# A change to a kernel

A Trainium2 kernel in raw Bass. Each change is traced through the code before it is run; then its result is given, and at the end why.

## The inputs

From the reference program:

~~~python
kernel_name = 'mk_adj_preln_d4_adj_256_7150a2'
~~~

The reference program's inputs, by name, type and shape:

~~~text
x: float32 [32, 512, 256]
adj: int32 [512, 512]
L0_gnn_W: float32 [256, 256]
L0_gnn_a: float32 [4, 128]
L1_gnn_mlp1_w: float32 [256, 512]
L1_gnn_mlp1_b: float32 [512]
L1_gnn_mlp2_w: float32 [512, 256]
L1_gnn_mlp2_b: float32 [256]
L1_gnn_W_fc: float32 [512, 512]
L1_gnn_a_fc: float32 [1024, 1]
L1_gnn_W_hand: float32 [256, 256]
L1_gnn_a_hand: float32 [512, 1]
L2_gnn_W: float32 [256, 256]
L2_gnn_a: float32 [512, 1]
L3_gnn_W: float32 [256, 256]
L3_gnn_a: float32 [512, 1]
~~~

## The kernel

This version passes the check below. Parts that the changes do not touch are left out, as marked.

~~~python
from contextlib import ExitStack
import concourse.bass as bass
from concourse import mybir
ALU = mybir.AluOpType
ACT = mybir.ActivationFunctionType
F32 = mybir.dt.float32
F32R = mybir.dt.float32r
I32 = mybir.dt.int32
U8 = mybir.dt.uint8
AXX = mybir.AxisListType.X
B, N, F = 32, 512, 256
NBLK = 4
PTILES = 5
TINY = 1e-37
EPS = 1e-5
SHIFT = 30.0
LANES = 3
RINGS = ((0, 1, 2), (3, 4, 5), (6, 7))
XSLOTS = 4
PARTS2 = ("hi", "lo")
SHARED = {
    "stat": (4, 4, 2), "ve": (4,), "rs": (4,), "hn": (4, 4), "hT": (4, 2), "hThi": (4, 2), "hTlo": (4, 2),
    "h": (5, 4), "raw": (5, 4), "sc": (5, 5), "TM": (5,), "E": (5, 3), "row": (8,),
    "P": (8, 4), "hw": (4, 4), "att": (3, 4), "den": (3, 4, 2), "hs": (2, 2), "S": (2,), "Sb": (2,),
}
ONCE = {
    "rowc": (1,), "hw0": (4,), "att0": (4, 4), "den0": (4, 2), "y0": (4,), "e0": (4, 2), "x0": (4, 2),
    "m1": (4,), "m1a": (4,), "o1hi": (4,), "o1lo": (4,), "hs2": (4,), "hw2": (4,), "attf": (8,), "rDf": (4,),
    "ef": (8, 2), "mf": (8,), "ef2": (8,), "zf": (8,), "zT": (4,), "o2": (4,), "o2hi": (4,), "o2lo": (4,),
    "m2": (2,), "m2a": (2,), "o3hi": (2,), "o3lo": (2,), "r3": (2,), "r3c": (2,),
    "yh": (4,), "yh2": (4,), "eh": (4,), "mh": (4,), "eh2": (4,), "gh": (4,), "xh": (4, 2),
    "e2": (4, 2), "x2": (4, 2), "y3": (4,), "x3": (4, 2),
}
USES = (
    [("hT0", k, "hTlo", (0, k)) for k in range(2)] + [("h0", i, "raw", (0, i)) for i in range(4)]
    + [("TM0", 0, "sc", (0, 1)), ("row", 0, "P", (0, 3))]
    + [u for h in range(4) for u in (
        ([("row", h + 1, "P", (h + 1, 3))] if h < 3 else []) + [("att0", h, "y0", (h,))])]
    + [("hT1", k, "hTlo", (1, k)) for k in range(2)] + [("m1", i, "m1a", (i,)) for i in range(4)]
    + [("h1", i, "raw", (1, i)) for i in range(4)]
    + [("TM1", 0, "sc", (1, 1)), ("hs2", 0, "hw2", (0,)), ("row", 4, "rowc", (0,))]
    + [("hs2", i, "hw2", (i,)) for i in range(1, 4)]
    + [("attf", q, "ef", (q, 1)) for q in range(8)] + [("zT", k, "o2", (k,)) for k in range(4)]
    + [("m2", 0, "m2a", (0,)), ("m2", 1, "m2a", (1,)), ("S", 0, "Sb", (0,))]
    + [("r3", i, "r3c", (i,)) for i in range(2)]
    + [("h2", i, "raw", (2, i)) for i in range(4)] + [("TM2", 0, "sc", (2, 1)), ("row", 5, "P", (5, 3))]
    + [("att0b", i, "yh", (i,)) for i in range(4)]
    + [("hT2", k, "hTlo", (2, k)) for k in range(2)] + [("h3", i, "raw", (3, i)) for i in range(4)]
    + [("TM3", 0, "sc", (3, 1)), ("row", 6, "P", (6, 3))] + [("att1b", i, "e2", (i, 1)) for i in range(4)]
    + [("hT3", k, "hTlo", (3, k)) for k in range(2)] + [("S", 1, "Sb", (1,))]
    + [("h4", i, "raw", (4, i)) for i in range(4)]
    + [("TM4", 0, "sc", (4, 1)), ("row", 7, "P", (7, 3))] + [("att2b", i, "y3", (i,)) for i in range(4)]
)
USE_AT = {(name, i): n for n, (name, i, _, _) in enumerate(USES)}
TURNS = {
    "pe": (
        "ww22112111100w11www1w1w01011220022www0ww22121021w121122w2120121w20w01110ww1ww1102www210102020w20w11w"
        "0w20120101121w10w20w001101w1w211122w212w121121w1"),
    "dve": (
        "ww2w1w22111w122w21www102w2wwww0002w22ww2w2w22w0ww02w121w222w21w2210ww10w21www2w00022022ww00210022222"
        "001ww0211w221w10w1112ww2221w110w1221w1200211w1w0110w20w0w1121w11212210w120000011w122w00w22w0001w02w1"
        "w022w111122222"),
    "act": (
        "222211221211122212001211010122100121211220w12212221w222121111w1111122101112ww1122112102121122011w210"
        "11211211211122"),
    "pool": (
        "11w1w1w1222"),
}
def in_turns(batch, turns, loading):
    going, loads = {}, loading()
    for t in range(B + LANES):
        for c in turns:
            if c == "w":
                next(loads, None)
                continue
            b = t - int(c)
            if 0 <= b < B:
                if b not in going:
                    going[b] = batch(b)
                next(going[b], None)
    for left in [loads] + list(going.values()):
        for _ in left:
            pass
class Waits:
    def __init__(self, e):
        self.e, self.seen = e, {}
    def wait_ge(self, sem, value):
        if value > self.seen.get(sem.name, 0):
            self.seen[sem.name] = value
            self.e.wait_ge(sem, value)
def build(nc, x_d, adj_d, L0_W, L0_a, m1_w, m1_b, m2_w, m2_b, fc_w, fc_a, ha_w, ha_a, L2_W, L2_a, L3_W, L3_a, out_d):
    ctx = ExitStack()
    with ctx:
        def sb(name, shape, dt=F32):
            return ctx.enter_context(nc.sbuf_tensor(name, shape, dt))
        def new_sem(name):
            return ctx.enter_context(nc.semaphore(name))
        bank = [ctx.enter_context(nc.psum_tensor(f"bank{i}", [128, 512], F32)) for i in range(8)]
        identr = sb("identr", [128, 128], F32R)
        ident = identr[:, :].bitcast(F32)
# ... lines 101 to 107 left out
        def weights(name, kb, fo, nq):
            return {"hi": sb(name + "_hi", [128, kb, fo + nq], F32R),
                    "lo": sb(name + "_lo", [128, kb, fo + nq], F32R), "kb": kb, "fo": fo, "nq": nq}
        W0 = weights("w0", 2, 256, 8)
        WM1 = weights("wm1", 2, 512, 0)
        WFC = weights("wfc", 4, 512, 2)
        WM2 = weights("wm2", 4, 256, 0)
        WHA = weights("wha", 2, 256, 2)
        W2 = weights("w2", 2, 256, 2)
        W3 = weights("w3", 2, 256, 2)
        xs = [sb(f"x{i}", [128, NBLK, F]) for i in range(XSLOTS)]
        R = [sb(f"R{s}", [128, PTILES, N]) for s in range(LANES)]
        Z = [sb(f"Z{s}", [128, 2080]) for s in range(LANES)]
        raw = [Z[s][:, 0:1056].rearrange("p (b n) -> p b n", n=264) for s in range(LANES)]
        hns = [Z[s][:, 0:1024].rearrange("p (b n) -> p b n", n=256) for s in range(LANES)]
        ends = [Z[s][:, 1056:2080] for s in range(LANES)]
        hT = [{p: sb(f"hT{s}{p}", [128, 2, N], F32R) for p in PARTS2} for s in range(LANES)]
        hws = [sb(f"hw{s}", [128, NBLK, 514]) for s in range(LANES)]
        hvs = [hws[s][:, :, 0:264].rearrange("p b (h n) -> p b h n", n=66) for s in range(LANES)]
        rowt = [sb(f"rowt{s}", [128, N]) for s in range(LANES)]
        O1 = sb("O1", [128, 4, N])
        oT = {p: sb(f"oT{p}", [128, 4, N], F32R) for p in PARTS2}
        NH = 4
        sm = [{
            "st": sb(f"st{s}", [128, NBLK, 6]), "mv": sb(f"mv{s}", [128, NBLK, 2]),
            "ve": sb(f"ve{s}", [128, NBLK]), "rs": sb(f"rs{s}", [128, NBLK]),
            "tm": sb(f"tm{s}", [128, NH]),
            "T": sb(f"T{s}", [128, NH]), "A": sb(f"A{s}", [128, 3, NH, NBLK]),
            "E": sb(f"E{s}", [128, 3, NH, NBLK]),
            "D": sb(f"D{s}", [128, NH, NBLK]), "rD": sb(f"rD{s}", [128, NH, NBLK]),
            "hs": sb(f"hs{s}", [128, 2]), "hsr": sb(f"hsr{s}", [128, 2, 2], F32R),
# ... lines 139 to 142 left out
        xin = [new_sem(f"xin{i}") for i in range(XSLOTS)]
        xout = [new_sem(f"xout{i}") for i in range(XSLOTS)]
# ... lines 145 to 148 left out
        s_mrow, s_mT, s_mTe, s_mask = (new_sem(n) for n in ("mrow", "mT", "mTe", "mask"))
        def up(kind, b):
            return sems[kind][b % LANES if kind in SHARED else 0]
        def at(kind, b, *i):
            shape = SHARED[kind] if kind in SHARED else ONCE[kind]
            n = b // LANES if kind in SHARED else b
            for k, size in zip(i, shape, strict=True):
                n = n * size + k
            return up(kind, b), n + 1
        def f32(ap):
            return ap.bitcast(F32)
        def bank_no(b, name, i=0):
            ring = RINGS[b % LANES]
            return ring[(b // LANES * len(USES) + USE_AT[name, i]) % len(ring)]
        def bank_of(b, name, i=0):
            return bank[bank_no(b, name, i)]
        def freed(b, name, i=0):
            ring = RINGS[b % LANES]
            n = b // LANES * len(USES) + USE_AT[name, i] - len(ring)
            if n < 0:
                return (s_wAl, 24) if b % LANES == 2 else (s_id, 1)
            _, _, kind, k = USES[n % len(USES)]
            return at(kind, n // len(USES) * LANES + b % LANES, *k)
        x_v = x_d.rearrange("n (p b) f -> n p b f", b=NBLK)
        o_v = out_d.rearrange("n (p b) f -> n p b f", b=NBLK)
# ... lines 174 to 179 left out
        LOADS = [(W0, L0_W, "heads", (0,)), (WM1, m1_w, None, (0,)), (WFC, fc_w, fc_a, (0, 1)), (WM2, m2_w, None, (0,)),
                 (WHA, ha_w, ha_a, (0,)), (W2, L2_W, L2_a, (0,)), (W3, L3_W, L3_a, (0,))]
        KB = [w["kb"] for w, _, _, _ in LOADS]
        K_BEFORE = [sum(KB[:n]) for n in range(8)]
        QK_BEFORE = [sum(w["kb"] for w, _, a, _ in LOADS[:n] if a is not None) for n in range(8)]
        Q_BEFORE = [sum(1 for _, _, a, _ in LOADS[:n] if a is not None) for n in range(8)]
        AL_BEFORE = [sum(8 if isinstance(a, str) else 2 for _, _, a, _ in LOADS[:n] if a is not None) for n in range(8)]
        def wl_count(n, c):
            return sum(1 for _, _, _, cs in LOADS[:n + 1] if c in cs) + (1 if n > 0 else 0)
        def stage(n):
            w, _, _, cs = LOADS[n]
            per = 1024 // w["fo"]
            return [halves[k // per].rearrange("p a n -> p (a n)")[:, k % per * w["fo"]:(k % per + 1) * w["fo"]]
                    for k in range(w["kb"])]
        def sync_loads(e, w):
            for n, (wt, w_d, a_d, cs) in enumerate(LOADS):
                fo, kb = wt["fo"], wt["kb"]
                per = 1024 // fo
                wv = w_d.rearrange("(k p) n -> p k n", p=128)
                for c in cs:
                    k0, k1 = c * per, min(kb, (c + 1) * per)
                    if n == 0:
                        w.wait_ge(s_id, 1)
                    elif n == 1:
                        w.wait_ge(s_mT, 16)
                    else:
                        w.wait_ge(s_wlo, K_BEFORE[n])
                        w.wait_ge(s_wT, QK_BEFORE[n])
                    dst = halves[c].rearrange("p a n -> p (a n)")[:, 0:(k1 - k0) * fo].rearrange("p (k n) -> p k n", n=fo)
                    e.dma_start(dst, wv[:, k0:k1, :]).then_inc(s_wl[c], 16)
                if a_d is not None:
                    w.wait_ge(s_az, Q_BEFORE[n] + 1)
                    if isinstance(a_d, str):
                        for h in range(4):
                            for t in range(2):
                                p0 = (h % 2) * 64
                                e.dma_start(a_st[p0:p0 + 64, h // 2, t * 4 + h:t * 4 + h + 1],
                                            L0_a[h, t * 64:(t + 1) * 64].rearrange("(p o) -> p o", o=1),
                                            allow_slow_non_contiguous=True).then_inc(s_al, 16)
                    else:
                        ob = fo // 128
                        for t in range(2):
                            e.dma_start(a_st[:, 0:ob, t],
                                        a_d[t * ob * 128:(t + 1) * ob * 128, 0].rearrange("(k p) -> p k", p=128),
                                        allow_slow_non_contiguous=True).then_inc(s_al, 16)
                if n == 0:
                    for half in range(2):
                        if half == 0:
                            w.wait_ge(s_wlo, 2)
                            w.wait_ge(s_wT, 2)
                        e.dma_start(halves[half].bitcast(I32), adj_v[:, 2 * half:2 * half + 2, :]).then_inc(s_wl[half], 16)
                    e.dma_start(b1[:, :], m1_b.rearrange("(k p) -> p k", p=128),
                                allow_slow_non_contiguous=True).then_inc(s_bias, 16)
                    e.dma_start(b2[:, :], m2_b.rearrange("(k p) -> p k", p=128),
                                allow_slow_non_contiguous=True).then_inc(s_bias, 16)
# ... lines 235 to 262 left out
        def scalar_load(e, w, n):
            wt, _, _, cs = LOADS[n]
            tiles = stage(n)
            for c in cs:
                w.wait_ge(s_wl[c], 16 * wl_count(n, c))
            for k in range(wt["kb"]):
                e.copy(wt["hi"][:, k, 0:wt["fo"]], tiles[k]).then_inc(s_whi)
            yield
# ... lines 271 to 341 left out
        def mm3(e, out, a, c, first, last, group=True):
            for q, (u, v) in enumerate(((a[0], c[0]), (a[0], c[1]), (a[1], c[0]))):
                i = e.matmul(out, u, v, start=first and q == 0, stop=last and q == 2, skip_group_check=not group)
            return i
        def tensor_batch(e, w, b):
            s = b % LANES
            m, hw, hv, P, hn = sm[s], hws[s], hvs[s], R[s], hns[s]
            def turn(l):
                w.wait_ge(s_id, 1)
                for k in range(2):
                    w.wait_ge(*freed(b, f"hT{l}", k))
                    bk = bank_of(b, f"hT{l}", k)
                    for n in range(NBLK):
                        w.wait_ge(*at("hn", b, l, n))
                        i = e.transpose(bk[:, n * 128:(n + 1) * 128], hn[:, n, k * 128:(k + 1) * 128], ident[:, :])
                    i.then_inc(up("hT", b))
                    yield
            def project(l, src, wt, f0, ready):
                n = 256 + wt["nq"]
                for i in range(NBLK):
                    w.wait_ge(*freed(b, f"h{l}", i))
                    bk = bank_of(b, f"h{l}", i)
                    cols = slice(i * 128, (i + 1) * 128)
                    for k in range(wt["kb"]):
                        w.wait_ge(*ready[k])
                        ins = mm3(e, bk[:, 0:n], (src["hi"][:, k, cols], src["lo"][:, k, cols]),
                                  (wt["hi"][:, k, f0:f0 + n], wt["lo"][:, k, f0:f0 + n]), k == 0, k == wt["kb"] - 1)
                    ins.then_inc(up("h", b))
                    yield
            def top(l, nh):
                w.wait_ge(*freed(b, f"TM{l}"))
                w.wait_ge(*at("sc", b, l, 0))
                bk = bank_of(b, f"TM{l}")
                for h in range(nh):
                    i = e.transpose(bk[:, h * 128:(h + 1) * 128], m["tm"][:, h:h + 1].broadcast_to([128, 128]),
                                    ident[:, :])
                i.then_inc(up("TM", b))
                yield
            def row(p, l, h):
                w.wait_ge(*freed(b, "row", p))
                w.wait_ge(*at("E", b, l, 0))
                bk = bank_of(b, "row", p)
                for n in range(NBLK):
                    i = e.transpose(bk[:, n * 128:(n + 1) * 128], m["E"][:, 0, h, n:n + 1].broadcast_to([128, 128]),
                                    ident[:, :])
                i.then_inc(up("row", b))
                yield
            def attend(a, l, p):
                for i in range(NBLK):
                    w.wait_ge(*freed(b, f"att{a}b", i))
                    bk = bank_of(b, f"att{a}b", i)
                    for j in range(NBLK):
                        w.wait_ge(*at("hw", b, l - 1, j))
                        w.wait_ge(*at("P", b, p, j))
                        ins = e.matmul(bk[:, 0:257], P[:, j, i * 128:(i + 1) * 128], hw[:, j, 0:257],
                                       start=(j == 0), stop=(j == NBLK - 1))
                        if j < NBLK - 1 and not i:
                            yield
                    ins.then_inc(up("att", b))
                    yield
            def sums(q, wt):
                w.wait_ge(*at("hs", b, q, 1))
                w.wait_ge(*freed(b, "S", q))
                bk = bank_of(b, "S", q)
                for k in range(2):
                    a = tuple(m["hsr"][:, k, p:p + 1].broadcast_to([128, 128]) for p in range(2))
                    i = mm3(e, bk[:, 0:256], a, (wt["hi"][:, k, 0:256], wt["lo"][:, k, 0:256]), k == 0, k == 1)
                i.then_inc(up("S", b))
                yield
            yield from turn(0)
            w.wait_ge(s_wAl, 4)
            yield from project(0, hT[s], W0, 0, [at("hTlo", b, 0, k) for k in range(2)])
            yield from top(0, 4)
            yield from row(0, 0, 0)
            for h in range(4):
                if h < 3:
                    yield from row(h + 1, 0, h + 1)
                w.wait_ge(*freed(b, "att0", h))
                bk = bank_of(b, "att0", h)
                for j in range(NBLK):
                    w.wait_ge(*at("hw0", b, j))
                    w.wait_ge(*at("P", b, h, j))
                    for i in range(NBLK):
                        ins = e.matmul(bk[:, i * 66:i * 66 + 65], P[:, (4 * h + j) % PTILES, i * 128:(i + 1) * 128],
                                       hv[:, j, h, 0:65], start=(j == 0 and i == 0), stop=(j == NBLK - 1),
                                       skip_group_check=True)
                    ins.then_inc(up("att0", b))
                    yield
            yield from turn(1)
            w.wait_ge(s_wlo, K_BEFORE[2])
            for fo in range(4):
                w.wait_ge(*freed(b, "m1", fo))
                cols = slice(fo * 128, (fo + 1) * 128)
                for k in range(2):
# ... lines 436 to 438 left out
                i.then_inc(up("m1", b))
                yield
            w.wait_ge(s_wAl, 12)
            yield from project(1, oT, WFC, 256, [at("o1lo", b, k) for k in range(4)])
            yield from top(1, 1)
            for n in range(NBLK):
                if n == 1:
                    yield from row(4, 1, 0)
                w.wait_ge(*freed(b, "hs2", n))
                cols = slice(n * 128, (n + 1) * 128)
                for k in range(4):
                    i = mm3(e, bank_of(b, "hs2", n)[:, 0:256], (oT["hi"][:, k, cols], oT["lo"][:, k, cols]),
                            (WFC["hi"][:, k, 0:256], WFC["lo"][:, k, 0:256]), k == 0, k == 3)
                i.then_inc(up("hs2", b))
                yield
            for q in range(8):
                i, c0, n = q // 2, q % 2 * 257, 257 - q % 2
                w.wait_ge(*freed(b, "attf", q))
                for j in range(NBLK):
                    w.wait_ge(*at("P", b, 4, j))
                    w.wait_ge(*at(("hw", "hw2")[q % 2], b, *((0, j) if q % 2 == 0 else (j,))))
                    ins = e.matmul(bank_of(b, "attf", q)[:, 0:n], P[:, j, i * 128:(i + 1) * 128],
                                   hw[:, j, c0:c0 + n], start=(j == 0), stop=(j == NBLK - 1))
# ... lines 462 to 465 left out
            for fo in range(4):
                w.wait_ge(*freed(b, "zT", fo))
                bk = bank_of(b, "zT", fo)
                c0 = (fo * 128 + 256) % 512
# ... lines 470 to 475 left out
            for k in range(4):
                for fo in range(2):
                    if k == 0:
                        w.wait_ge(*freed(b, "m2", fo))
                    cols = slice(fo * 128, (fo + 1) * 128)
                    w.wait_ge(*at("o2lo", b, k))
# ... lines 482 to 487 left out
            for bp in range(2):
                w.wait_ge(*at("m2a", b, 1))
                w.wait_ge(*freed(b, "r3", bp))
                bk = bank_of(b, "r3", bp)
                for bb in range(2):
# ... lines 493 to 495 left out
                                        ident[:, :])
                i.then_inc(up("r3", b))
                yield
            w.wait_ge(s_wAl, 16)
            yield from project(2, hT[s], WHA, 0, [at("o3lo", b, k) for k in range(2)])
            yield from top(2, 1)
            yield from row(5, 2, 0)
            yield from attend(0, 2, 5)
            yield from turn(2)
            w.wait_ge(s_wAl, 20)
            yield from project(3, hT[s], W2, 0, [at("hTlo", b, 2, k) for k in range(2)])
            yield from top(3, 1)
            yield from row(6, 3, 0)
            yield from attend(1, 3, 6)
            yield from turn(3)
            w.wait_ge(s_wAl, 24)
            yield from sums(1, W3)
            yield from project(4, hT[s], W3, 0, [at("hTlo", b, 3, k) for k in range(2)])
            yield from top(4, 1)
            yield from row(7, 4, 0)
            yield from attend(2, 4, 7)
        def stats(e, w, b, l, n):
            m = sm[b % LANES]
            e.bn_stats(m["st"][:, n, :], xs[b % XSLOTS][:, n, :]).then_inc(up("stat", b))
            w.wait_ge(*at("stat", b, l, n, 0))
            e.bn_aggr(m["mv"][:, n, :], m["st"][:, n, :]).then_inc(up("stat", b))
        def variance(e, w, b, l):
            m = sm[b % LANES]
            w.wait_ge(*at("stat", b, l, 3, 1))
            e.tensor_scalar(m["ve"][:, :], m["mv"][:, :, 1], EPS, None, ALU.add).then_inc(up("ve", b))
        def entry(e, w, b):
            if b < B:
                w.wait_ge(xin[b % XSLOTS], 16 * (b // XSLOTS + 1))
            for n in range(NBLK):
                if b < B:
                    stats(e, w, b, 0, n)
                yield
            if b < B:
                variance(e, w, b, 0)
            yield
        def vector_batch(e, w, b):
# ... lines 537 to 539 left out
            def normalize(l):
                w.wait_ge(*at("rs", b, l))
                for n in range(NBLK):
                    e.tensor_scalar(hn[:, n, :], x[:, n, :], m["mv"][:, n, 0:1], m["rs"][:, n:n + 1],
                                    ALU.subtract, ALU.mult).then_inc(up("hn", b))
                    yield
                for k in range(2):
                    w.wait_ge(*at("hThi", b, l, k))
                    e.scalar_tensor_tensor(hT[s]["lo"][:, k, :], bank_of(b, f"hT{l}", k)[:, :], 0.0,
                                           f32(hT[s]["hi"][:, k, :]), ALU.max, ALU.subtract).then_inc(up("hTlo", b))
                    yield
            def scores(l, nh):
                sc = raw[s][:, :, 256:256 + 2 * nh].rearrange("p b q -> p q b")
                w.wait_ge(*at("raw", b, l, 3))
                e.tensor_reduce(m["tm"][:, 0:nh], sc[:, nh:2 * nh, :], AXX, ALU.max).then_inc(up("sc", b))
                yield
                w.wait_ge(*at("TM", b, l))
                v2 = bank_of(b, f"TM{l}")[:, 0:nh * 128].rearrange("p (h n) -> p h n", h=nh)
                e.tensor_reduce(m["T"][:, 0:nh], v2, AXX, ALU.max).then_inc(up("sc", b))
                w.wait_ge(*at("sc", b, l, 1))
                Tb = m["T"][:, 0:nh].rearrange("p (h o) -> p h o", o=1).broadcast_to([128, nh, NBLK])
                e.tensor_tensor(m["A"][:, 1, 0:nh, :], sc[:, 0:nh, :], Tb, ALU.add).then_inc(up("sc", b))
                e.tensor_tensor(m["A"][:, 0, 0:nh, :], sc[:, nh:2 * nh, :], Tb, ALU.subtract).then_inc(up("sc", b))
                w.wait_ge(*at("sc", b, l, 2))
                e.tensor_scalar(m["A"][:, 1, 0:nh, :], m["A"][:, 1, 0:nh, :], 0.0, None, ALU.max).then_inc(up("sc", b))
                yield
            def weigh(p, l, h, mask):
                w.wait_ge(*at("E", b, l, 1))
                w.wait_ge(*at("row", b, p))
                for j in range(NBLK):
                    t = (4 * p + j) % PTILES if p < 4 else j
                    if 4 * p + j >= PTILES and p < 4:
                        w.wait_ge(*at("att0", b, (4 * p + j - PTILES) // 4, (4 * p + j - PTILES) % 4))
                    e.scalar_tensor_tensor(P[:, t, :], bank_of(b, "row", p)[:, :], m["E"][:, 1, h, j:j + 1],
                                           mask[:, j, :], ALU.max, ALU.mult).then_inc(up("P", b))
                    yield
            def divisor(a, i):
                bk = bank_of(b, f"att{a}b", i)
                w.wait_ge(*at("att", b, a, i))
                e.tensor_scalar(m["D"][:, 0, i:i + 1], bk[:, 256:257], TINY, None, ALU.max).then_inc(up("den", b))
                w.wait_ge(*at("den", b, a, i, 0))
                e.reciprocal(m["rD"][:, 0, i:i + 1], m["D"][:, 0, i:i + 1]).then_inc(up("den", b))
                yield
            def split_sums(q):
                e.tensor_copy(m["hsr"][:, :, 0], m["hs"][:, :]).then_inc(up("hs", b))
                w.wait_ge(*at("hs", b, q, 0))
                e.tensor_tensor(m["hsr"][:, :, 1], m["hs"][:, :], f32(m["hsr"][:, :, 0]), ALU.subtract).then_inc(up("hs", b))
                yield
            if b in (1, 2):
# ... lines 589 to 592 left out
            if b >= LANES:
                w.wait_ge(*at("x3", b - LANES, 3, 1))
            yield from normalize(0)
            yield from scores(0, 4)
# ... lines 597 to 600 left out
                e.tensor_tensor(hv[:, n, :, 0:64], rv[:, n], wb, ALU.mult).then_inc(up("hw0", b))
# ... lines 602 to 604 left out
            for h in range(4):
                if h < 3:
                    yield from weigh(h + 1, 0, h + 1, maskT["ne"])
                ov = bank_of(b, "att0", h)[:, 0:264].rearrange("p (i n) -> p i n", n=66)
                w.wait_ge(*at("att0", b, h, 3))
                e.tensor_scalar(m["D"][:, h, :], ov[:, :, 64], TINY, None, ALU.max).then_inc(up("den0", b))
                w.wait_ge(*at("den0", b, h, 0))
                e.reciprocal(m["rD"][:, h, :], m["D"][:, h, :]).then_inc(up("den0", b))
                rb = m["rD"][:, h, :].rearrange("p (i o) -> p i o", o=1).broadcast_to([128, NBLK, 64])
                y = ends[s][:, h % 2 * 512:h % 2 * 512 + 256].rearrange("p (i n) -> p i n", n=64)
                ex = ends[s][:, h % 2 * 512 + 256:h % 2 * 512 + 512].rearrange("p (i n) -> p i n", n=64)
                xh = x[:, :, h * 64:(h + 1) * 64]
                w.wait_ge(*at("den0", b, h, 1))
                e.tensor_tensor(y, ov[:, :, 0:64], rb, ALU.mult).then_inc(up("y0", b))
                yield
                w.wait_ge(*at("e0", b, h, 1))
                e.scalar_tensor_tensor(ex, ex, 1.0, y, ALU.min, ALU.add).then_inc(up("x0", b))
                w.wait_ge(*at("x0", b, h, 0))
                e.scalar_tensor_tensor(xh, ex, -1.0, xh, ALU.add, ALU.add).then_inc(up("x0", b))
                yield
            w.wait_ge(*at("x0", b, 3, 1))
            for n in range(NBLK):
                stats(e, w, b, 1, n)
                yield
            variance(e, w, b, 1)
            yield
            yield from normalize(1)
            yield from scores(1, 1)
            w.wait_ge(*at("E", b, 1, 1))
            w.wait_ge(*at("rowc", b, 0))
            for j in range(NBLK):
                e.tensor_scalar(P[:, j, :], rowt[s][:, 0:512], m["E"][:, 1, 0, j:j + 1], None, ALU.max).then_inc(up("P", b))
                yield
            def small(q):
                ex = exf(q)
                w.wait_ge(*at("ef", b, q, 1))
                e.tensor_scalar(ex, ex, 1.0, None, ALU.min).then_inc(up("mf", b))
                yield
            def joined(q):
                z = Z[s][:, q * 256:(q + 1) * 256]
                w.wait_ge(*at("ef2", b, q))
                e.scalar_tensor_tensor(z, exf(q), -1.0, z, ALU.add, ALU.add).then_inc(up("zf", b))
                yield
            def exf(q):
                return (R[s][:, 4, 0:256], R[s][:, 4, 256:512], rowt[s][:, 0:256], rowt[s][:, 256:512])[q % 4]
# ... lines 650 to 679 left out
            def first(i):
                w.wait_ge(*at("yh", b, i))
                w.wait_ge(*at("Sb", b, 0))
                e.scalar_tensor_tensor(tA[:, i, :], m["Sb"][:, :], empty["gt"][:, i:i + 1], tA[:, i, :],
                                       ALU.mult, ALU.add).then_inc(up("yh2", b))
                yield
            def second(i):
                w.wait_ge(*at("eh", b, i))
                e.tensor_scalar(tB[:, i, :], tB[:, i, :], 1.0, None, ALU.min).then_inc(up("mh", b))
                w.wait_ge(*at("r3c", b, i // 2))
                e.scalar_tensor_tensor(tA[:, i, :], tA[:, i, :], 0.0, hw[:, i, 257:513],
                                       ALU.max, ALU.add).then_inc(up("gh", b))
                yield
            def third(i):
                w.wait_ge(*at("gh", b, i))
                w.wait_ge(*at("eh2", b, i))
                e.scalar_tensor_tensor(tA[:, i, :], tB[:, i, :], -1.0, tA[:, i, :], ALU.add, ALU.add).then_inc(up("xh", b))
                w.wait_ge(*at("xh", b, i, 0))
                e.scalar_tensor_tensor(x[:, i, :], tA[:, i, :], 0.0, x[:, i, :], ALU.max, ALU.add).then_inc(up("xh", b))
                w.wait_ge(*at("xh", b, i, 1))
                stats(e, w, b, 2, i)
                yield
# ... lines 702 to 716 left out
            def finish2(i):
                w.wait_ge(*at("e2", b, i, 1))
                e.scalar_tensor_tensor(tA[:, i, :], tB[:, i, :], 1.0, tA[:, i, :], ALU.min, ALU.add).then_inc(up("x2", b))
                w.wait_ge(*at("x2", b, i, 0))
                e.scalar_tensor_tensor(x[:, i, :], tA[:, i, :], -1.0, x[:, i, :], ALU.add, ALU.add).then_inc(up("x2", b))
                w.wait_ge(*at("x2", b, i, 1))
                stats(e, w, b, 3, i)
                yield
# ... lines 725 to 736 left out
            def finish3(i):
                w.wait_ge(*at("y3", b, i))
                w.wait_ge(*at("Sb", b, 1))
                e.scalar_tensor_tensor(tA[:, i, :], m["Sb"][:, :], empty["ne"][:, i:i + 1], tA[:, i, :],
                                       ALU.mult, ALU.add).then_inc(up("x3", b))
                w.wait_ge(*at("x3", b, i, 0))
                e.scalar_tensor_tensor(x[:, i, :], tA[:, i, :], 0.0, x[:, i, :], ALU.max, ALU.add).then_inc(up("x3", b))
                yield
# ... lines 745 to 749 left out
        def scalar_batch(e, w, b):
# ... lines 751 to 753 left out
            def relu_hi(l):
                for k in range(2):
                    w.wait_ge(*at("hT", b, l, k))
                    if l == 3:
                        e.activation(hT[s]["hi"][:, k, :], bank_of(b, f"hT{l}", k)[:, :], ACT.Relu,
                                     accum_out=m["hs"][:, k:k + 1]).then_inc(up("hThi", b))
                    else:
                        e.activation(hT[s]["hi"][:, k, :], bank_of(b, f"hT{l}", k)[:, :], ACT.Relu).then_inc(up("hThi", b))
                    yield
            def evacuate(l, n):
                for i in range(NBLK):
                    w.wait_ge(*at("h", b, l, i))
                    e.copy(raw[s][:, i, 0:n], bank_of(b, f"h{l}", i)[:, 0:n]).then_inc(up("raw", b))
                    yield
            def exps(l, nh, alpha, last):
                w.wait_ge(*at("sc", b, l, 4))
                w.wait_ge(s_const, 1)
                for out, src, sc in ((m["E"][:, 0, 0:nh, :], 1, -(1.0 - alpha)), (m["E"][:, 1, 0:nh, :], 0, 1.0 - alpha),
                                     (last, 0, alpha)):
                    e.activation(out, m["A"][:, src, 0:nh, :], ACT.Exp, bias=kshift[:, 0:1], scale=sc).then_inc(up("E", b))
                yield
            def scale(l):
                w.wait_ge(*at("E", b, l, 2))
                for n in range(NBLK):
                    e.activation(hw[:, n, 0:256], raw[s][:, n, 0:256], ACT.Copy,
                                 scale=hw[:, n, 256:257]).then_inc(up("hw", b))
                    yield
# ... lines 781 to 784 left out
            for h in range(4):
                y = ends[s][:, h % 2 * 512:h % 2 * 512 + 256]
                ex = ends[s][:, h % 2 * 512 + 256:h % 2 * 512 + 512]
                w.wait_ge(*at("y0", b, h))
                e.activation(ex, y, ACT.Exp).then_inc(up("e0", b))
                w.wait_ge(*at("e0", b, h, 0))
                e.activation(y, y, ACT.Relu).then_inc(up("e0", b))
                yield
            yield from relu_hi(1)
# ... lines 794 to 797 left out
            for fo in range(4):
                w.wait_ge(*at("m1", b, fo))
                e.activation(O1[:, fo, :], bank_of(b, "m1", fo)[:, :], ACT.Relu, bias=b1[:, fo:fo + 1]).then_inc(up("m1a", b))
                w.wait_ge(*at("m1a", b, fo))
                e.copy(oT["hi"][:, fo, :], O1[:, fo, :]).then_inc(up("o1hi", b))
                yield
            yield from evacuate(1, 258)
            yield from exps(1, 1, 0.2, wcol)
            w.wait_ge(*at("row", b, 4))
            e.copy(rowt[s][:, 0:512], bank_of(b, "row", 4)[:, :]).then_inc(up("rowc", b))
            yield
            yield from scale(1)
            for n in range(NBLK):
                w.wait_ge(*at("hs2", b, n))
                e.activation(hw[:, n, 257:513], bank_of(b, "hs2", n)[:, 0:256], ACT.Copy,
                             scale=hw[:, n, 256:257]).then_inc(up("hw2", b))
                yield
            def exf(q):
                return (R[s][:, 4, 0:256], R[s][:, 4, 256:512], rowt[s][:, 0:256], rowt[s][:, 256:512])[q % 4]
            def again(q):
                w.wait_ge(*at("mf", b, q))
                e.activation(exf(q), exf(q), ACT.Exp, bias=minus1[:, 0:1]).then_inc(up("ef2", b))
                yield
# ... lines 821 to 854 left out
            def second(i):
                w.wait_ge(*at("mh", b, i))
                e.activation(tB[:, i, :], tB[:, i, :], ACT.Exp, bias=minus1[:, 0:1]).then_inc(up("eh2", b))
                yield
# ... lines 859 to 886 left out
            for i in range(NBLK):
                w.wait_ge(*at("den", b, 2, i, 1))
                e.activation(tA[:, i, :], bank_of(b, "att2b", i)[:, 0:256], ACT.Copy,
                             scale=m["rD"][:, 0, i:i + 1]).then_inc(up("y3", b))
                yield
        def power(e, w, b, l):
            if b < B:
                m = sm[b % LANES]
                w.wait_ge(*at("ve", b, l))
                e.tensor_tensor(m["rs"][:, :], m["ve"][:, :], mhalf[:, :], ALU.pow).then_inc(up("rs", b))
            yield
        def pool_batch(e, w, b):
            yield from power(e, w, b, 1)
            for fo in range(4):
                w.wait_ge(*at("o1hi", b, fo))
                e.tensor_tensor(oT["lo"][:, fo, :], O1[:, fo, :], f32(oT["hi"][:, fo, :]),
                                ALU.subtract).then_inc(up("o1lo", b))
                yield
            yield from power(e, w, b, 2)
            yield from power(e, w, b, 3)
            yield from power(e, w, b + LANES, 0)
        block = ctx.enter_context(nc.Block())
        @block.sync
        def _(e):
            w = Waits(e)
            for b in range(LANES):
                e.dma_start(xs[b][:, :, :], x_v[b]).then_inc(xin[b], 16)
            sync_loads(e, w)
            for b in range(B):
                if b + LANES < B:
                    n = b + LANES
                    if n >= XSLOTS:
                        w.wait_ge(xout[n % XSLOTS], 16 * (n // XSLOTS))
                    e.dma_start(xs[n % XSLOTS][:, :, :], x_v[n]).then_inc(xin[n % XSLOTS], 16)
                w.wait_ge(*at("x3", b, 3, 1))
                e.dma_start(o_v[b], xs[b % XSLOTS][:, :, :]).then_inc(xout[b % XSLOTS], 16)
            for i in range(XSLOTS):
                w.wait_ge(xout[i], 16 * (B // XSLOTS))
        @block.tensor
        def _(e):
            w = Waits(e)
            def loading():
                yield from tensor_masks(e, w)
                for n in range(1, 7):
                    yield from tensor_load(e, w, n)
            for _ in tensor_load(e, w, 0):
                pass
            in_turns(lambda b: tensor_batch(e, w, b), TURNS["pe"], loading)
        @block.vector
        def _(e):
            w = Waits(e)
            def loading():
                for b in range(LANES):
                    yield from entry(e, w, b)
                yield from vector_masks(e, w)
                for n in range(1, 7):
                    yield from vector_load(e, w, n)
            w.wait_ge(s_const, 1)
            e.tensor_copy(identr[:, :], id_st).then_inc(s_id)
            for _ in vector_load(e, w, 0):
                pass
            in_turns(lambda b: vector_batch(e, w, b), TURNS["dve"], loading)
        @block.scalar
        def _(e):
            w = Waits(e)
            def loading():
                for n in range(1, 7):
                    yield from scalar_load(e, w, n)
            for _ in scalar_load(e, w, 0):
                pass
            in_turns(lambda b: scalar_batch(e, w, b), TURNS["act"], loading)
        @block.gpsimd
        def _(e):
            w = Waits(e)
            e.memset(kshift[:, :], SHIFT)
            e.memset(minus1[:, :], -1.0)
            e.memset(mhalf[:, :], -0.5)
            e.memset(id_st, 0.0).then_inc(s_zero)
            w.wait_ge(s_zero, 1)
            e.affine_select(out=id_st, in_=id_st, compare_op=ALU.not_equal, fill=1.0, base=0, pattern=[[-1, 128]],
                            channel_multiplier=1).then_inc(s_const)
            def loading():
                for b in range(LANES):
                    yield from power(e, w, b, 0)
            in_turns(lambda b: pool_batch(e, w, b), TURNS["pool"], loading)
_INS = ["x", "adj", "L0_gnn_W", "L0_gnn_a", "L1_gnn_mlp1_w", "L1_gnn_mlp1_b", "L1_gnn_mlp2_w", "L1_gnn_mlp2_b",
        "L1_gnn_W_fc", "L1_gnn_a_fc", "L1_gnn_W_hand", "L1_gnn_a_hand", "L2_gnn_W", "L2_gnn_a", "L3_gnn_W",
        "L3_gnn_a"]
def kernel(**inputs):
# ... lines 976 to 981 left out
    for name in _INS:
        a = _np.ascontiguousarray(inputs[name])
        arrays[f"in_{name}_dram"] = a
        args.append(nc.dram_tensor(f"in_{name}_dram", a.shape, _mybir.dt.from_np(a.dtype), kind="ExternalInput").ap())
    args.append(nc.dram_tensor("out_0_dram", (B, N, F), F32, kind="ExternalOutput").ap())
# ... lines 987 to 990 left out
~~~

## The check

Each version is built for the chip and then run in the instruction-level simulator with its race detector on. The run must end, and the outputs must be finite and agree with the reference within bounds. A version can fail by a data race, a semaphore race, a deadlock, NaN or inf, wrong values, a read of memory that it has not written, or a refusal by the build. The simulator fills memory that was never written with NaN and refuses most reads of bytes that still belong to an earlier tile. The race detector takes semaphore waits and drains, with what follows from them, as order. Queue order serves between TensorE's matmuls and transposes, except in the row-tile case below; on another engine it does not order a compute instruction's write after an earlier compute instruction's read, whatever the distance. It also counts as data races, when nothing orders them, two engines on one PSUM bank and 32-partition quadrant, reads included; two matmuls from different row tiles of one tiling mode into one bank and quadrant; and two Pool instructions in which different Q7 cores both read or both write the same 16 partitions, the cores being counted from each operand's start partition. A wait on an engine's compute instruction covers its earlier compute instructions. Most reads of SBUF or PSUM bytes last written under another tensor's name are refused, padding included.

## Change 1, to the kernel above

~~~diff
--- before.py
+++ after.py
@@ -20,11 +20,11 @@
 PARTS2 = ("hi", "lo")
 SHARED = {
     "stat": (4, 4, 2), "ve": (4,), "rs": (4,), "hn": (4, 4), "hT": (4, 2), "hThi": (4, 2), "hTlo": (4, 2),
-    "h": (5, 4), "raw": (5, 4), "sc": (5, 5), "TM": (5,), "E": (5, 3), "row": (8,),
-    "P": (8, 4), "hw": (4, 4), "att": (3, 4), "den": (3, 4, 2), "hs": (2, 2), "S": (2,), "Sb": (2,),
+    "h": (5, 4), "raw": (5, 4), "sc": (5, 5), "TM": (5,), "E": (5, 3),
+    "P": (8, 4), "rowd": (5,), "rowl": (6,), "rowm": (1,), "hw": (4, 4), "att": (3, 4), "den": (3, 4, 2), "hs": (2, 2), "S": (2,), "Sb": (2,),
 }
 ONCE = {
-    "rowc": (1,), "hw0": (4,), "att0": (4, 4), "den0": (4, 2), "y0": (4,), "e0": (4, 2), "x0": (4, 2),
+    "hw0": (4,), "att0": (4, 4), "den0": (4, 2), "y0": (4,), "e0": (4, 2), "x0": (4, 2),
     "m1": (4,), "m1a": (4,), "o1hi": (4,), "o1lo": (4,), "hs2": (4,), "hw2": (4,), "attf": (8,), "rDf": (4,),
     "ef": (8, 2), "mf": (8,), "ef2": (8,), "zf": (8,), "zT": (4,), "o2": (4,), "o2hi": (4,), "o2lo": (4,),
     "m2": (2,), "m2a": (2,), "o3hi": (2,), "o3lo": (2,), "r3": (2,), "r3c": (2,),
@@ -33,38 +33,38 @@
 }
 USES = (
     [("hT0", k, "hTlo", (0, k)) for k in range(2)] + [("h0", i, "raw", (0, i)) for i in range(4)]
-    + [("TM0", 0, "sc", (0, 1)), ("row", 0, "P", (0, 3))]
-    + [u for h in range(4) for u in (
-        ([("row", h + 1, "P", (h + 1, 3))] if h < 3 else []) + [("att0", h, "y0", (h,))])]
+    + [("TM0", 0, "sc", (0, 1))]
+    + [("att0", h, "y0", (h,)) for h in range(4)]
     + [("hT1", k, "hTlo", (1, k)) for k in range(2)] + [("m1", i, "m1a", (i,)) for i in range(4)]
     + [("h1", i, "raw", (1, i)) for i in range(4)]
-    + [("TM1", 0, "sc", (1, 1)), ("hs2", 0, "hw2", (0,)), ("row", 4, "rowc", (0,))]
-    + [("hs2", i, "hw2", (i,)) for i in range(1, 4)]
+    + [("TM1", 0, "sc", (1, 1))] + [("hs2", i, "hw2", (i,)) for i in range(4)]
     + [("attf", q, "ef", (q, 1)) for q in range(8)] + [("zT", k, "o2", (k,)) for k in range(4)]
     + [("m2", 0, "m2a", (0,)), ("m2", 1, "m2a", (1,)), ("S", 0, "Sb", (0,))]
     + [("r3", i, "r3c", (i,)) for i in range(2)]
-    + [("h2", i, "raw", (2, i)) for i in range(4)] + [("TM2", 0, "sc", (2, 1)), ("row", 5, "P", (5, 3))]
+    + [("h2", i, "raw", (2, i)) for i in range(4)] + [("TM2", 0, "sc", (2, 1))]
     + [("att0b", i, "yh", (i,)) for i in range(4)]
     + [("hT2", k, "hTlo", (2, k)) for k in range(2)] + [("h3", i, "raw", (3, i)) for i in range(4)]
-    + [("TM3", 0, "sc", (3, 1)), ("row", 6, "P", (6, 3))] + [("att1b", i, "e2", (i, 1)) for i in range(4)]
+    + [("TM3", 0, "sc", (3, 1))] + [("att1b", i, "e2", (i, 1)) for i in range(4)]
     + [("hT3", k, "hTlo", (3, k)) for k in range(2)] + [("S", 1, "Sb", (1,))]
     + [("h4", i, "raw", (4, i)) for i in range(4)]
-    + [("TM4", 0, "sc", (4, 1)), ("row", 7, "P", (7, 3))] + [("att2b", i, "y3", (i,)) for i in range(4)]
+    + [("TM4", 0, "sc", (4, 1))] + [("att2b", i, "y3", (i,)) for i in range(4)]
 )
 USE_AT = {(name, i): n for n, (name, i, _, _) in enumerate(USES)}
 TURNS = {
     "pe": (
-        "ww22112111100w11www1w1w01011220022www0ww22121021w121122w2120121w20w01110ww1ww1102www210102020w20w11w"
-        "0w20120101121w10w20w001101w1w211122w212w121121w1"),
+        "1ww11200www2w22wwwwww22ww120111ww100101w2w2ww1w0222212w1111w1w111www1ww1w112222ww222w100100221w00202"
+        "20221102010101111020w00211211w2112121200"),
     "dve": (
-        "ww2w1w22111w122w21www102w2wwww0002w22ww2w2w22w0ww02w121w222w21w2210ww10w21www2w00022022ww00210022222"
-        "001ww0211w221w10w1112ww2221w110w1221w1200211w1w0110w20w0w1121w11212210w120000011w122w00w22w0001w02w1"
-        "w022w111122222"),
+        "www1w1wwwww00wwwww0ww022ww22202ww022w22w22ww22wwwww22222w22w1ww1ww222w2wwww0ww2w2w01w2w1w1ww210wwwww"
+        "0ww100010111201222012011w2222222211110122220100222012221102110200212111110w1100200201011200202000002"
+        "w21000122202w2"),
     "act": (
-        "222211221211122212001211010122100121211220w12212221w222121111w1111122101112ww1122112102121122011w210"
-        "11211211211122"),
+        "1111020222221220221122ww11001012w211112202211212121121121121w222w11111w22011221222121221212011011011"
+        "2111212112101"),
     "pool": (
-        "11w1w1w1222"),
+        "111w122w2w0"),
+    "sp": (
+        "11020202021121"),
 }
 def in_turns(batch, turns, loading):
     going, loads = {}, loading()
@@ -122,8 +122,9 @@
         hns = [Z[s][:, 0:1024].rearrange("p (b n) -> p b n", n=256) for s in range(LANES)]
         ends = [Z[s][:, 1056:2080] for s in range(LANES)]
         hT = [{p: sb(f"hT{s}{p}", [128, 2, N], F32R) for p in PARTS2} for s in range(LANES)]
-        hws = [sb(f"hw{s}", [128, NBLK, 514]) for s in range(LANES)]
+        hws = [sb(f"hw{s}", [128, NBLK, 520]) for s in range(LANES)]
         hvs = [hws[s][:, :, 0:264].rearrange("p b (h n) -> p b h n", n=66) for s in range(LANES)]
+        rowd = nc.dram_tensor("rowd", [LANES, NBLK, N], F32)
         rowt = [sb(f"rowt{s}", [128, N]) for s in range(LANES)]
         O1 = sb("O1", [128, 4, N])
         oT = {p: sb(f"oT{p}", [128, 4, N], F32R) for p in PARTS2}
@@ -155,6 +156,13 @@
             for k, size in zip(i, shape, strict=True):
                 n = n * size + k
             return up(kind, b), n + 1
+        def landed(b, kind, i):
+            sem, n = at(kind, b, i)
+            return sem, 16 * n
+        def row_tile(s, p):
+            if p in (1, 2):
+                return hws[s][:, 2 * p - 2:2 * p, 264:520]
+            return rowt[s][:, :].rearrange("p (a n) -> p a n", a=2)
         def f32(ap):
             return ap.bitcast(F32)
         def bank_no(b, name, i=0):
@@ -377,15 +385,6 @@
                                     ident[:, :])
                 i.then_inc(up("TM", b))
                 yield
-            def row(p, l, h):
-                w.wait_ge(*freed(b, "row", p))
-                w.wait_ge(*at("E", b, l, 0))
-                bk = bank_of(b, "row", p)
-                for n in range(NBLK):
-                    i = e.transpose(bk[:, n * 128:(n + 1) * 128], m["E"][:, 0, h, n:n + 1].broadcast_to([128, 128]),
-                                    ident[:, :])
-                i.then_inc(up("row", b))
-                yield
             def attend(a, l, p):
                 for i in range(NBLK):
                     w.wait_ge(*freed(b, f"att{a}b", i))
@@ -412,10 +411,7 @@
             w.wait_ge(s_wAl, 4)
             yield from project(0, hT[s], W0, 0, [at("hTlo", b, 0, k) for k in range(2)])
             yield from top(0, 4)
-            yield from row(0, 0, 0)
             for h in range(4):
-                if h < 3:
-                    yield from row(h + 1, 0, h + 1)
                 w.wait_ge(*freed(b, "att0", h))
                 bk = bank_of(b, "att0", h)
                 for j in range(NBLK):
@@ -442,8 +438,6 @@
             yield from project(1, oT, WFC, 256, [at("o1lo", b, k) for k in range(4)])
             yield from top(1, 1)
             for n in range(NBLK):
-                if n == 1:
-                    yield from row(4, 1, 0)
                 w.wait_ge(*freed(b, "hs2", n))
                 cols = slice(n * 128, (n + 1) * 128)
                 for k in range(4):
@@ -499,20 +493,17 @@
             w.wait_ge(s_wAl, 16)
             yield from project(2, hT[s], WHA, 0, [at("o3lo", b, k) for k in range(2)])
             yield from top(2, 1)
-            yield from row(5, 2, 0)
             yield from attend(0, 2, 5)
             yield from turn(2)
             w.wait_ge(s_wAl, 20)
             yield from project(3, hT[s], W2, 0, [at("hTlo", b, 2, k) for k in range(2)])
             yield from top(3, 1)
-            yield from row(6, 3, 0)
             yield from attend(1, 3, 6)
             yield from turn(3)
             w.wait_ge(s_wAl, 24)
             yield from sums(1, W3)
             yield from project(4, hT[s], W3, 0, [at("hTlo", b, 3, k) for k in range(2)])
             yield from top(4, 1)
-            yield from row(7, 4, 0)
             yield from attend(2, 4, 7)
         def stats(e, w, b, l, n):
             m = sm[b % LANES]
@@ -565,13 +556,17 @@
                 yield
             def weigh(p, l, h, mask):
                 w.wait_ge(*at("E", b, l, 1))
-                w.wait_ge(*at("row", b, p))
+                if p in (1, 2):
+                    w.wait_ge(*landed(b, "rowm", 0))
+                else:
+                    w.wait_ge(*landed(b, "rowl", 0 if p == 0 else p - 2))
                 for j in range(NBLK):
                     t = (4 * p + j) % PTILES if p < 4 else j
                     if 4 * p + j >= PTILES and p < 4:
                         w.wait_ge(*at("att0", b, (4 * p + j - PTILES) // 4, (4 * p + j - PTILES) % 4))
-                    e.scalar_tensor_tensor(P[:, t, :], bank_of(b, "row", p)[:, :], m["E"][:, 1, h, j:j + 1],
-                                           mask[:, j, :], ALU.max, ALU.mult).then_inc(up("P", b))
+                    e.scalar_tensor_tensor(P[:, t, :].rearrange("p (a n) -> p a n", a=2), row_tile(s, p),
+                                           m["E"][:, 1, h, j:j + 1], mask[:, j, :].rearrange("p (a n) -> p a n", a=2),
+                                           ALU.max, ALU.mult).then_inc(up("P", b))
                     yield
             def divisor(a, i):
                 bk = bank_of(b, f"att{a}b", i)
@@ -631,7 +626,7 @@
             yield from normalize(1)
             yield from scores(1, 1)
             w.wait_ge(*at("E", b, 1, 1))
-            w.wait_ge(*at("rowc", b, 0))
+            w.wait_ge(*landed(b, "rowl", 2))
             for j in range(NBLK):
                 e.tensor_scalar(P[:, j, :], rowt[s][:, 0:512], m["E"][:, 1, 0, j:j + 1], None, ALU.max).then_inc(up("P", b))
                 yield
@@ -803,9 +798,6 @@
                 yield
             yield from evacuate(1, 258)
             yield from exps(1, 1, 0.2, wcol)
-            w.wait_ge(*at("row", b, 4))
-            e.copy(rowt[s][:, 0:512], bank_of(b, "row", 4)[:, :]).then_inc(up("rowc", b))
-            yield
             yield from scale(1)
             for n in range(NBLK):
                 w.wait_ge(*at("hs2", b, n))
@@ -905,6 +897,48 @@
             yield from power(e, w, b, 2)
             yield from power(e, w, b, 3)
             yield from power(e, w, b + LANES, 0)
+        def sync_batch(e, w, b):
+            s = b % LANES
+            def spread(p, l):
+                w.wait_ge(*landed(b, "rowd", l))
+                if p == 3:
+                    w.wait_ge(*at("P", b, 0, 3))
+                to = rowd[s, p if l == 0 else 0, :].rearrange("(a n) -> a n", a=2)
+                e.dma_start(row_tile(s, p), to.partition_broadcast(128)).then_inc(up("rowl", b), 16)
+                yield
+            def write(l, nh):
+                w.wait_ge(*at("E", b, l, 0))
+                if l:
+                    w.wait_ge(*landed(b, "rowl", l))
+                elif b >= LANES:
+                    w.wait_ge(*landed(b - LANES, "rowl", 5))
+                e.dma_start(rowd[s, 0:nh, :].rearrange("h (n p) -> p h n", p=128), m["E"][:, 0, 0:nh, :],
+                            allow_slow_non_contiguous=True).then_inc(up("rowd", b), 16)
+                yield
+            m = sm[s]
+            yield from write(0, 4)
+            yield from spread(0, 0)
+            to = rowd[s, 1:3, :].rearrange("h (a n) -> (h a) n", a=2)
+            e.dma_start(hws[s][:, :, 264:520], to.partition_broadcast(128)).then_inc(up("rowm", b), 16)
+            yield
+            yield from spread(3, 0)
+            yield from write(1, 1)
+            yield from spread(4, 1)
+            yield from write(2, 1)
+            yield from spread(5, 2)
+            if b + LANES < B:
+                n = b + LANES
+                if n >= XSLOTS:
+                    w.wait_ge(xout[n % XSLOTS], 16 * (n // XSLOTS))
+                e.dma_start(xs[n % XSLOTS][:, :, :], x_v[n]).then_inc(xin[n % XSLOTS], 16)
+            yield
+            yield from write(3, 1)
+            yield from spread(6, 3)
+            yield from write(4, 1)
+            yield from spread(7, 4)
+            w.wait_ge(*at("x3", b, 3, 1))
+            e.dma_start(o_v[b], xs[b % XSLOTS][:, :, :]).then_inc(xout[b % XSLOTS], 16)
+            yield
         block = ctx.enter_context(nc.Block())
         @block.sync
         def _(e):
@@ -912,14 +946,7 @@
             for b in range(LANES):
                 e.dma_start(xs[b][:, :, :], x_v[b]).then_inc(xin[b], 16)
             sync_loads(e, w)
-            for b in range(B):
-                if b + LANES < B:
-                    n = b + LANES
-                    if n >= XSLOTS:
-                        w.wait_ge(xout[n % XSLOTS], 16 * (n // XSLOTS))
-                    e.dma_start(xs[n % XSLOTS][:, :, :], x_v[n]).then_inc(xin[n % XSLOTS], 16)
-                w.wait_ge(*at("x3", b, 3, 1))
-                e.dma_start(o_v[b], xs[b % XSLOTS][:, :, :]).then_inc(xout[b % XSLOTS], 16)
+            in_turns(lambda b: sync_batch(e, w, b), TURNS["sp"], lambda: iter(()))
             for i in range(XSLOTS):
                 w.wait_ge(xout[i], 16 * (B // XSLOTS))
         @block.tensor
~~~

### Trace

1. Hunks in order.
- SHARED/ONCE: `row` and `rowc` go; `rowd` (5,), `rowl` (6,), `rowm` (1,) arrive, one semaphore per lane.
- USES: the eight `row` entries go, so ring positions shift.
- TURNS: new strings for pe, dve, act, pool; a new `sp` string.
- `hws` widens from 514 to 520 columns; new DRAM tensor `rowd` [3, 4, 512].
- `landed` gives 16·n; `row_tile` gives `hws[s][:, 2p-2:2p, 264:520]` for p in (1, 2), else `rowt[s]`.
- Tensor: `row` and its calls are removed.
- `weigh`: waits on `rowm` or `rowl`, reads `row_tile`.
- Vector L1: `rowc` wait becomes `landed(b, "rowl", 2)`.
- Scalar: the copy into `rowt` is removed.
- `sync_batch` added; the sync loop becomes `in_turns`.

The deciding lines are partly left out (loaders, scalar 821–854, vector 589–604 and 650–679, the setting of `hv` column 64).

2. Counts per batch. `rowd`: `write` l = 0..4, five increments, matching (5,). `rowl`: `spread` for p = 0, 3, 4, 5, 6, 7, indices 0..5, matching (6,). `weigh` maps p=0→0, p=3→1, p=5→3, p=6→4, p=7→5; L1 uses index 2 for p=4. `rowm`: one. For b=3, lane 0, `landed(3,"rowl",0)` = 16·(6+1) = 112. Indices agree.

3. Step count of `sp`. `sync_batch` yields: write0, spread0, rowm, spread3, write1, spread4, write2, spread5, x load, write3, spread6, write4, spread7, out: 14. The string `11020202021121` holds '0' four times, '1' five times, '2' five times: 14. Turn b issues write0, spread0, rowm, spread3; turn b+1 issues write1, spread4, write2, spread5, x load; turn b+2 issues write3, spread6, write4, spread7, out. For pe, eight yields are removed and the digits fall by about that much.

4. Can two DMAs on one semaphore be in flight together? The Trainium skill, "DMA: Bandwidth & Descriptors", states that a shared count can then be met before the earlier transfer has landed. On `rowl`: spread3 waits `at("P", b, 0, 3)`, and `weigh(0)` waited `rowl` index 0 first, so spread0 has landed. spread4 follows write1, which waits `landed(b,"rowl",1)`; write l waits index l, the spread just before. write0 of b waits `landed(b - LANES, "rowl", 5)`. On `rowd`: each spread waits its write, and the next write follows on the same sequencer. `rowm` is single per batch and is waited by `weigh(1)`. Each increment is therefore preceded by a wait on the previous full count.

5. `rowd` in DRAM. write1 overwrites `rowd[s, 0]`, read last by spread0, which landed before P(0,3), waited by spread3. Rows 1..2 are read by the rowm DMA, issued after spread0's wait on `rowd` 0. The next write0 waits E(b+3,0,0), downstream of the vector `weigh(1)` of b that waited `rowm`. Closed. Layout: block n of partition p goes to column n·128+p, the same order as the removed transposes.

6. `E[:, 0]` read by the write DMA, overwritten by the next `exps`. `exps(l+1)` waits sc(l+1,4); the vector engine issues `scores(l+1)` after `weigh` waited a `rowl` count, whose spread waited `rowd` l. The read is complete by then.

7. `rowt` as spread target. spread3 against `weigh(0)` reads: the wait on P(0,3) covers them. spread4 against `weigh(3)`: write1 waits E(1,0) ← sc(1,4), a later vector instruction. spread5 against the L1 reads and `exf(2..3)`: write2 waits E(2,0) ← sc(2,4) ← raw(2,3) ← h2 ← o3lo ← m2 ← o2 ← zT, which follows `joined`; `joined(q)` waits `ef2`, covering the scalar accesses. spread6, spread7 and the next batch's spread0 go through E the same way, after x3(b−3). Writes to `exf` come after attf, which waits P(4,j) and so the landing.

8. The rowm DMA writes `hws[s][:, :, 264:520]`. Earlier users in batch b−3: the rowm DMA, the `weigh(1)` and `weigh(2)` reads, `hw[:, n, 257:513]` from `hw2`, the attf reads, r3c and `second`. The sequencer has waited E(b,0,0) ← sc(b,0,4); the vector engine waited x3(b−3,3,1) before `normalize(0)`, so `second` and its r3c waits are covered, and the attf matmuls precede att(b−3), which `divisor` waited. In batch b the `hv` writes stay in columns 0..263, disjoint. Later writer: `hw2` waits hs2 ← PE after project(1) ← o1lo ← m1 ← hTlo(1), a vector instruction after `weigh(2)`. Closed. The name stays `hw{s}`. Blocks 0..1 carry row 1, blocks 2..3 row 2, as `row_tile` reads them.

9. Waits lost with `row`. The PE loses `at("E", b, l, 0)`; att matmuls still wait P, which waits E(l,1). `freed` waits go with the banks no longer used. The new neighbours in the rings: att0(h) on lane 2 (two banks) waits `y0(h−2)`; `weigh(h+1)` waits att0 of earlier heads only, e.g. p=3, j=3 waits att0(2,2), whose bank was freed by y0(0), issued earlier on the vector engine. hs2(0) follows TM1 with `freed`. The scalar engine loses `at("row", b, 4)`; `scale(1)` keeps E(1,2).

10. Operands. `scalar_tensor_tensor` now has both tensor inputs in SBUF, both from partition 0, shapes [128, 2, 256]; the `hws` view steps 520 elements inside the partition row of 2080. The write DMA has 4-byte runs with `allow_slow_non_contiguous`: 2048 elements over 16 engines, far under 65,535. For nh=4 the DRAM side has h step 512, n step 128, p step 1. The broadcast source has 128 outermost. SBUF grows by 3·4·6·4 = 288 bytes per partition; the full total cannot be formed from the printed lines.

11. Deadlock on the sync queue? `sync_loads` runs entirely before any `sync_batch` step. The vector `weigh(0)` of b=0 now needs spread0, hence all seven weight loads, which wait `s_wlo`, `s_wT`, `s_az` from loader steps. Do those steps precede batch 0's `weigh`? Each engine runs the whole string at t=0, with its 'w' steps. The new dve string puts about 60 'w' in its first 102 characters, with at most ten '0' among them: `normalize` takes 6 steps, `scores` 2, then the `hw0` steps. The first `weigh` comes after nearly all 'w'. On pe, all but one 'w' come before the fifth '0'... the late one precedes most att0 steps. The act string has six 'w' for six loads; its '0' steps (2+4+1+4) are spread among them, and the `e0` steps wait y0 late. On pool the three 'w' serve `power(b,0)`. The loader step counts are left out, so this cannot be closed by count; the visible order shows no cycle.

12. Steady state on sp. In turn t: write1, spread4 of b−1; write0(b), write3(b−2), spread0, spread6, rowm, write4, spread3, spread7; write2, spread5(b−1), out(b−2), x load. The x load for n = b'+3 waits `xout` of batch b'−1, issued one step earlier in the same turn. Last batch: b=31 finishes at t=33 < 35. In the dve string the '2' run precedes the late '0' and '1' runs consistently with that order; no cycle is found.

13. Weighing. No certain fault emerged. The riskiest new access is the rowm DMA into `hws[s][:, :, 264:520]`, closed by `w.wait_ge(*at("E", b, l, 0))` in `write` together with `w.wait_ge(*at("x3", b - LANES, 3, 1))`. Residual possibilities are a deadlock in the start-up order of step 11 and a build refusal of the strided DMA or of the extra space. The forecast is a pass.

Verdict before the run: it passes the check (chance of passing: 66 in 100).

### Result

The version passed the check. It also gave the right result on a Trainium2 chip.

## Why change 1 passed

A near version deadlocked:

~~~text
DeadlockException: Deadlock detected!
simulate(): machine quiescent with 5 timeline(s) still parked — deadlock:
  Core 0: SP is stuck at I-102 (EventSemaphore, just after kernel.py:215): xout0 (Sem209) is 0 and must be >= 128. Nothing found on this core adds to it.
  Core 0: PL is stuck at I-525 (EventSemaphore, just after kernel.py:873): barrier_Pool_Activation_PE_DVE_SP_gather (Sem96) is 3 and must be >= 4. SP I-522 (Drain) would add 1, but comes 3 instructions after I-102, where SP is stuck.
[cut]
~~~

From that version to this one:

~~~diff
--- before.py
+++ after.py
@@ -51,5 +51,20 @@
 )
 USE_AT = {(name, i): n for n, (name, i, _, _) in enumerate(USES)}
-TURNS = {"pe": "", "dve": "", "act": "", "pool": "", "sp": ""}
+TURNS = {
+    "pe": (
+        "1ww11200www2w22wwwwww22ww120111ww100101w2w2ww1w0222212w1111w1w111www1ww1w112222ww222w100100221w00202"
+        "20221102010101111020w00211211w2112121200"),
+    "dve": (
+        "www1w1wwwww00wwwww0ww022ww22202ww022w22w22ww22wwwww22222w22w1ww1ww222w2wwww0ww2w2w01w2w1w1ww210wwwww"
+        "0ww100010111201222012011w2222222211110122220100222012221102110200212111110w1100200201011200202000002"
+        "w21000122202w2"),
+    "act": (
+        "1111020222221220221122ww11001012w211112202211212121121121121w222w11111w22011221222121221212011011011"
+        "2111212112101"),
+    "pool": (
+        "111w122w2w0"),
+    "sp": (
+        "11020202021121"),
+}
 def in_turns(batch, turns, loading):
     going, loads = {}, loading()
~~~

Every increment on `rowd`, `rowl` and `rowm` is ordered after the previous full count. The rule is from the Trainium skill, "DMA: Bandwidth & Descriptors": two DMAs in flight on one semaphore can fill a count early. `write` closes it with `w.wait_ge(*landed(b, "rowl", l))`, and the p=3 spread with `w.wait_ge(*at("P", b, 0, 3))`.

The place that the near version tests is `TURNS`, a rule of the code: an engine issues one `batch(b)` step per digit, and `going[b]` is created only under a digit. `TURNS["sp"]` has 4 + 5 + 5 = 14 digits, one per yield of `sync_batch`, whose last step is the store that increments `xout`.

The near version shows what the strings prevent. With all five empty, `going` stays empty, no batch is issued and no store exists. SP goes from `sync_loads` to `w.wait_ge(xout[i], 16 * (B // XSLOTS))`, which is 16·8 = 128: I-102, "xout0 (Sem209) is 0 and must be >= 128. Nothing found on this core adds to it." Pool's barrier waits on SP's drain, which comes after I-102. In the kernel before the change the stores stood in a plain loop over `range(B)`; the change made them depend on the `sp` string. Nonempty but misordered strings: not run.

The trace in hindsight. The forecast was right. Steps 3, 4 and 8 decided it: 14 `sp` digits for 14 yields, single-flight DMA counts, and the `rowm` write ordered through E and x3. Step 11 miscounts. It says of the dve string "about 60 'w' in its first 102 characters"; the count is 55 there (60 is the whole string), while its "at most ten" '0' holds, with exactly ten. Its claim that on pe all but one 'w' come before the fifth '0' is false: 16 of the 36 come before it and 20 after. The act string holds 12 '0', not the 11 of its sum 2+4+1+4. Step 11 also rested on left-out loader lines, steps 7 and 8 on left-out vector and scalar lines, and step 12's "no cycle is found" was not traced. The result settles start-up order, steady state, the strided DMA and the 288 bytes.

To carry over. When DMAs move from a plain loop into a generator driven by a schedule string, count the string's digits against the generator's yields and confirm that every final wait, such as `xout` at 128, has issued producers. Check too that each shared DMA semaphore has one transfer in flight at a time, or that its waits take the total of those in flight.
